# A change to a kernel

A Trainium2 kernel in raw Bass. Each change is traced through the code before it is run; then its result is given, and at the end why.

## The inputs

From the reference program:

~~~python
kernel_name = 'mk_recurrent_d1_jaxref_r4_53a5fc'
~~~

The reference program's inputs, by name, type and shape:

~~~text
L0_attn_x: float32 [1, 2048, 512]
L0_attn_Wq: float32 [512, 2048]
L0_attn_Wk: float32 [512, 2048]
L0_attn_Wv: float32 [512, 2048]
L0_attn_Wz: float32 [512, 2048]
L0_attn_Wa: float32 [512, 16]
L0_attn_Wb: float32 [512, 16]
L0_attn_conv_q_w: float32 [2048, 4]
L0_attn_conv_k_w: float32 [2048, 4]
L0_attn_conv_v_w: float32 [2048, 4]
L0_attn_norm_w: float32 [2048]
L0_attn_Wout: float32 [2048, 512]
L0_ffn_up_weight: float32 [2048, 512]
L0_ffn_down_weight: float32 [512, 2048]
L0_ffn_up_scale: float32 [2048]
L0_ffn_down_scale: float32 [512]
L0_ffn_output_scale: float32 [1]
~~~

## The kernel

This version passes the check below. Parts that the changes do not touch are left out, as marked.

~~~python
import concourse.bass as bass
from concourse import mybir
from contextlib import ExitStack
def gated_recurrent_block_kernel(
    nc: bass.Bass,
    x: bass.AP,
    wq: bass.AP,
    wk: bass.AP,
    wv: bass.AP,
    wz: bass.AP,
    wa: bass.AP,
    wb: bass.AP,
    conv_q: bass.AP,
    conv_k: bass.AP,
    conv_v: bass.AP,
    norm_w: bass.AP,
    wout: bass.AP,
    up_t: bass.AP,
    down_t: bass.AP,
    up_scale: bass.AP,
    down_scale: bass.AP,
    output_scale: bass.AP,
    masks: bass.AP,
    rope_cos: bass.AP,
    rope_sin: bass.AP,
    out: bass.AP,
):
# ... lines 28 to 31 left out
    P = 128
    S, HID = x.shape
    KT = HID // P
    HD = wq.shape[1]
    D = P
    H = HD // D
    FH = up_t.shape[1]
    FT = FH // P
    CH = 512
    G = S // CH
    BC = CH // P
    NB = S // P
    LAGS = 4
    HALO = LAGS - 1
    TAPS = 4
    BW = P + LAGS
    AB = 2 * H
    LN_EPS, RMS_EPS, NORM_FLOOR = 1e-5, 1e-6, 1e-24
    SCALE = float(D) ** -0.5
    C_ID, C_SEL, C_HALO, C_BAND, C_PER, C_WIN = 0, P, 2 * P, 3 * P, 3 * P + BW, 3 * P + BW + LAGS
    WIN = 2 * LAGS
    o_scratch = nc.dram_tensor("o_scratch", [HD, S], fp32).ap()
    rq_scratch = nc.dram_tensor("rq_scratch", [G, P + LAGS, BC], fp32).ap()
    def wait(eng, sem, count):
        if isinstance(count, int) and count <= 0:
            return
        eng.wait_ge(sem, count)
    top = ExitStack()
    with top:
        def sb(name, shape, dt=fp32, at=top):
            return at.enter_context(nc.sbuf_tensor(name, shape, dt))
        def sem(name, at=top):
            return at.enter_context(nc.semaphore(name))
        const = sb("const", [P, masks.shape[1]])
        neg_half = sb("neg_half", [P, 2 * NB])
        gap_x = sb("gap_x", [P, 16])
        x_hi = sb("x_hi", [P, KT, S], f32r)
        x_lo = sb("x_lo", [P, KT, S], f32r)
        sq_sum = sb("sq_sum", [P, S])
# ... lines 71 to 73 left out
        nw_sb = sb("nw_sb", [P, H])
# ... lines 75 to 88 left out
        def sum_squares(bank, blocks):
            for b in blocks:
                last = nc.tensor.matmul(bank[:, 2 * b:2 * b + 2], sq_sum[:, b * P:(b + 1) * P],
                                        ones[:, :], start=True, stop=True)
            return last
        ident = const[:, C_ID:C_ID + P]
        sel_own = const[:, C_SEL:C_SEL + P]
        sel_next = const[:, C_HALO:C_HALO + P]
        band = const[:, C_BAND:C_BAND + BW]
        period = const[:, C_PER:C_PER + LAGS]
# ... lines 99 to 105 stand in the diff
            gate0 = sb("gate0", [P, NB, H * LAGS], at=att)
            raw = {n: sb(f"raw_{n}", [P, KT, D], at=att) for n in "qkvz"}
            gap_w = sb("gap_w", [P, 24], at=att)
            w_hi = {n: sb(f"whi_{n}", [P, KT, D], f32r, at=att) for n in "qkvz"}
            w_lo = {n: sb(f"wlo_{n}", [P, KT, D], f32r, at=att) for n in "qkvz"}
            w_dram = {"q": wq, "k": wk, "v": wv, "z": wz}
            raw_in = {n: sem(f"raw_in_{n}", att) for n in "qkvz"}
            whi_done = {n: sem(f"whi_done_{n}", att) for n in "qkvz"}
            wlo_done = {n: sem(f"wlo_done_{n}", att) for n in "qkvz"}
            def w_slice(n, h):
                return w_dram[n].rearrange("(t p) n -> p t n", p=P)[:, :, bass.ds(h * D, D)]
            attention(nc, locals())
        ffn_and_output(nc, locals())
def attention(nc, env):
    (fp32, f32r, ALU, ACT, P, S, HID, KT, H, D, CH, G, BC, NB, LAGS, HALO, TAPS, BW, AB, SCALE, LN_EPS,
     NORM_FLOOR, WIN, sb, sem, wait) = (
# ... lines 122 to 132 stand in the diff
    NC = H * G
    HALF = D // 2
    with ExitStack() as ctx:
        cos = sb("cos", [P, S], at=ctx)
        sin = sb("sin", [P, S], at=ctx)
        y = {n: sb(f"y_{n}", [P, 2, CH], at=ctx) for n in "qkv"}
        rot = {"k": sb("rot_k", [P, S], at=ctx)}
        v_tok = sb("v_tok", [P, NB, D], at=ctx)
        coef = sb("coef", [P, 2, BC, BW], at=ctx)
        rot["q"] = sb("rot_q", [P, S + LAGS], at=ctx)
        u = {n: sb(f"u_{n}", [P, 2, CH + HALO], at=ctx) for n in "qkv"}
        swapped = {n: sb(f"swapped_{n}", [P, 2, CH], at=ctx) for n in "qk"}
# ... lines 145 to 147 left out
        rq_own = sb("rq_own", [P, LAGS, BC], at=ctx)
        gate_k = sb("gate_k", [P, G, BC, LAGS], at=ctx)
        gates = sb("gates", [P, BC, LAGS], at=ctx)
        z_act = sb("z_act", [P, 2, CH], at=ctx)
        out_sq = sb("out_sq", [P, CH], at=ctx)
# ... lines 153 to 159 stand in the diff
        homes = (flat(up_raw[:, :, :, :], 4), flat(down_raw[:, :, :, :], 4), flat(v_tok[:, :, :], 3),
                 rot["k"][:, :])
        xt = [home.rearrange("p (b d) -> p b d", b=BC) for home in homes]
        spare = flat(coef[:, :, :, :], 4)
        stats = spare[:, 0:6 * NB].rearrange("p (b n) -> p b n", b=NB)
# ... lines 165 to 167 left out
        by_act = [b for b in range(NB) if b >= AHEAD and (b - AHEAD) % 2 == 0]
        unused = y["v"]
        ab_raw, ab_hi, ab_lo = raw["z"], w_hi["z"], w_lo["z"]
        ab_t = rot["q"][0:AB, 0:S]
        ab = out_sq[:, :].rearrange("p (b n) -> p b n", b=NB)
# ... lines 173 to 180 stand in the diff
        small_in = sem("small_in", ctx)
        ab_zeroed = sem("ab_zeroed", ctx)
        root_set = sem("root_set", ctx)
        ab_in = sem("ab_in", ctx)
        stats_done = sem("stats_done", ctx)
# ... lines 186 to 203 left out
        prod_done = sem("prod_done", ctx)
        tanh_done = sem("tanh_done", ctx)
        gate_done = sem("gate_done", ctx)
        tables_in = sem("tables_in", ctx)
        cleared = sem("cleared", ctx)
# ... lines 209 to 223 left out
        rq_in = sem("rq_in", ctx)
        rq_masked = sem("rq_masked", ctx)
        rq_joined = sem("rq_joined", ctx)
        scores_done = sem("scores_done", ctx)
        gates_done = sem("gates_done", ctx)
# ... lines 229 to 234 stand in the diff
        sq_asked = sem("sq_asked", ctx)
        sq_added = sem("sq_added", ctx)
        block = ctx.enter_context(nc.Block())
        def back(h, g, k):
            h2, g2 = (h, g - k) if g >= k else (h - 1, g - k + G)
            if isinstance(h2, int) and not 0 <= h2 < H:
                return None
            return h2, g2
# ... lines 243 to 253 left out
        def is_start(h, g):
            return isinstance(h, int) and h == 0 and g == 0
        def is_tail(h, g, step):
            return isinstance(h, int) and h == H and g == step
        def is_last(h):
            return isinstance(h, int) and h >= H - 1
        def cols(g):
            return slice(g * CH, (g + 1) * CH)
        @block.sync
        def _(sp):
# ... lines 264 to 266 left out
            for b in range(BC):
                sp.dma_start(xt[0][:, b, :], x_view[:, b, :]).then_inc(x_in[b], 16)
                if b == 0:
                    sp.dma_start(const[:, :], env["masks"]).then_inc(const_in, 16)
# ... lines 271 to 274 left out
            for n in "qk":
                sp.dma_start(raw[n][:, :, :], w_slice(n, 0)).then_inc(raw_in[n], 16)
            load_x(2)
            load_x(3)
            sp.dma_start(raw["v"][:, :, :], w_slice("v", 0)).then_inc(raw_in["v"], 16)
            for n in "qkv":
                sp.dma_start(cw[n][:, :], env[f"conv_{n}"]).then_inc(small_in, 16)
            sp.dma_start(nw_sb[:, :], env["norm_w"]).then_inc(small_in, 16)
# ... lines 283 to 286 left out
            sp.dma_start(raw["z"][:, :, :], w_slice("z", 0)).then_inc(raw_in["z"], 16)
            wait(sp, turned_x, 2 * BC)
            def load_weights(n, h):
                wait(sp, wlo_done[n], h)
                sp.dma_start(raw[n][:, :, :], w_slice(n, h)).then_inc(raw_in[n], 16)
            def step(h, g):
# ... lines 293 to 299 left out
                if at := back(h, g, 1):
# ... lines 301 to 304 left out
                    sp.dma_start(rq_scratch[g1, P:P + LAGS, 0:BC - 1], own[0:LAGS, 1:BC]).then_inc(rq_stored, 16)
                    first = own[0:LAGS, 0:1] if g1 > 0 else rot["q"][0:LAGS, S:S + 1]
                    sp.dma_start(rq_scratch[(g1 - 1) % G, P:P + LAGS, BC - 1:BC], first,
# ... lines 308 to 315 left out
                if at := back(h, g, 2):
                    g2 = at[1]
                    wait(sp, rq_stored, 48 * (c if back(h, g, 1) else c - 1))
                    runs = bass.AP(tensor=rq_scratch.tensor, offset=rq_scratch[g2].offset,
                                   ap=[[LAGS * BC, P // LAGS], [0, LAGS], [1, WIN * BC]])
                    sp.dma_start(rq_win[:, g2 % 2, :, :].rearrange("p j b -> p (j b)"), runs).then_inc(rq_in, 16)
                if at := back(h, g, 3):
                    h3, g3 = at
                    wait(sp, o_done, c - 2)
                    sp.dma_start(o_scratch[bass.ds(h3 * D, D), cols(g3)], o_buf[:, g3 % 2, :]
# ... lines 326 to 332 stand in the diff
            def root_of_variance(b):
                before = len([i for i in by_act if i < b])
                if b in by_act:
                    pool.wait_ge(squares_summed, before + 1)
                    nc.gpsimd.tensor_scalar(rstd[:, b:b + 1], mean_var[:, b, 1:2], 1.0 / HID, LN_EPS,
                                            ALU.mult, ALU.add).then_inc(var_eps, 1)
                else:
                    pool.wait_ge(moments, b + 1 - before)
                    nc.gpsimd.tensor_scalar(rstd[:, b:b + 1], mean_var[:, b, 1:2], LN_EPS, None, ALU.add
                                            ).then_inc(var_eps, 1)
                pool.wait_ge(var_eps, b + 1)
                nc.gpsimd.tensor_tensor(rstd[:, b:b + 1], rstd[:, b:b + 1], neg_half[:, b:b + 1], ALU.pow
                                        ).then_inc(rstd_done, 1)
            def mean_from_sum(i):
                mean = mean_var[:, by_act[i], 0:1]
                pool.wait_ge(x_summed, i + 1)
                nc.gpsimd.tensor_scalar(mean, mean, -1.0 / HID, None, ALU.mult).then_inc(minus_mean, 1)
            nc.gpsimd.memset(neg_half[:, :], -0.5).then_inc(root_set, 1)
            nc.gpsimd.memset(ab_raw[:, :, :], 0.0).then_inc(ab_zeroed, 1)
            pool.wait_ge(root_set, 1)
            for b in range(BC):
                root_of_variance(b)
            mean_from_sum(0)
            nc.gpsimd.memset(ones[:, :], 1.0).then_inc(ones_set, 1)
# ... lines 357 to 362 stand in the diff
                                        ALU.subtract).then_inc(wlo_done[n], 1)
            for b in range(BC, NB):
                if b + 2 in by_act and b > BC:
                    mean_from_sum(by_act.index(b + 2))
                root_of_variance(b)
                if b == 2 * BC - 1:
                    pool.wait_ge(abw_hi, 1)
                    nc.gpsimd.tensor_tensor(ab_lo[:, :, :], ab_raw[:, :, :], ab_hi[:, :, :].bitcast(fp32),
                                            ALU.subtract).then_inc(abw_lo, 1)
                if b in (BC + 1, 2 * BC + 1, 3 * BC + 1):
                    split_lo("qkv"[b // BC - 1], 0)
# ... lines 374 to 380 stand in the diff
                    h1, g1 = at
                    blocks = slice(g1 * BC, (g1 + 1) * BC)
                    wait(pool, norms_done, c)
                    pool.sem_inc(norms_seen, 1)
                    nc.gpsimd.tensor_scalar(norms[:, g1 % 2, :], norms[:, g1 % 2, :], NORM_FLOOR, None, ALU.max
# ... lines 386 to 388 left out
                    nc.gpsimd.tensor_tensor(rnorm[:, g1 % 2, :], norms[:, g1 % 2, :],
                                            neg_half[:, 0:2 * BC], ALU.pow).then_inc(root_done, 1)
                    wait(pool, root_done, c)
                    if is_start(h, g - 1):
                        pool.wait_ge(gate_done, 2)
                    nc.gpsimd.tensor_tensor(
                        gate_k[:, g1, :, :], gate0[:, blocks, bass.ds(h1 * LAGS, LAGS)],
                        rnorm[:, g1 % 2, BC:2 * BC][:, :, None].broadcast_to([P, BC, LAGS]),
                        ALU.mult).then_inc(rnorm_done, 1)
                if g == 1 and back(h, g, 0) and not (isinstance(h, int) and h == 0):
# ... lines 399 to 402 left out
                if at := back(h, g, 2):
# ... lines 404 to 406 left out
                    nc.gpsimd.tensor_tensor(win, win, window[:, :, None].broadcast_to([P, WIN, BC]), ALU.mult
                                            ).then_inc(rq_masked, 1)
                    wait(pool, rq_masked, c - 1)
                    nc.gpsimd.tensor_tensor(rq_own[:, :, :], win[:, 0:LAGS, :], win[:, LAGS:WIN, :], ALU.add
                                            ).then_inc(rq_joined, 1)
                    wait(pool, rq_joined, c - 1)
                    wait(pool, rnorm_done, c - 1)
# ... lines 414 to 424 stand in the diff
        def _(act):
            def ab_out(g):
                act.wait_ge(ab_proj, g + 1)
                nc.scalar.activation(ab_t[:, g * CH:(g + 1) * CH], ab_banks[g % 2][0:AB, :], ACT.Copy
                                     ).then_inc(abt_done, 1)
            def sum_x(i):
# ... lines 431 to 434 left out
                nc.scalar.activation(unused[:, 0, :], xt[b // BC][:, b % BC, :], ACT.Copy,
                                     accum_out=mean_var[:, b, 0:1]).then_inc(x_summed, 1)
            def sum_squares_of_x(i):
# ... lines 438 to 441 left out
                nc.scalar.activation(unused[:, 1, :], xt[b // BC][:, b % BC, :], ACT.Square,
                                     bias=mean_var[:, b, 0:1], accum_out=mean_var[:, b, 1:2]
                                     ).then_inc(squares_summed, 1)
            for b in range(NB):
                if b == BC:
                    act.wait_ge(ab_in, 32)
                    nc.scalar.activation(ab_hi[:, :, :], ab_raw[:, :, :], ACT.Copy).then_inc(abw_hi, 1)
                act.wait_ge(turned_x, b + 1)
                nc.scalar.activation(x_hi[:, :, b * P:(b + 1) * P],
                                     turn_banks[b % 4].rearrange("p (t n) -> p t n", t=KT),
                                     ACT.Copy).then_inc(hi_done, 1)
# ... lines 453 to 456 left out
                if b % 3 == 2 and b // 3 < 3:
                    n = "qkv"[b // 3]
                    act.wait_ge(raw_in[n], 16)
                    nc.scalar.activation(w_hi[n][:, :, :], raw[n][:, :, :], ACT.Copy).then_inc(whi_done[n], 1)
                if b == 2 * BC + 1:
                    ab_out(0)
# ... lines 463 to 469 stand in the diff
                nc.scalar.activation(w_hi[n][:, :, :], raw[n][:, :, :], ACT.Copy).then_inc(whi_done[n], 1)
            def silu_and_tap(n, bank, h, g, c):
                wait(act, proj_done[n], c + 1)
                wait(act, conv_done[n], 3 * (c - 1))
                nc.scalar.activation(u[n][:, g % 2, HALO:], bank[:, :], ACT.Silu).then_inc(silu_done[n], 1)
# ... lines 475 to 481 left out
                if g < G - 1:
                    nc.scalar.activation(u[n][:, (g + 1) % 2, 0:HALO], bank[:, CH - HALO:CH], ACT.Silu
                                         ).then_inc(silu_done[n], 1)
                else:
                    nc.scalar.activation(u[n][:, 0, 0:HALO], rot["q"][:, S:S + HALO], ACT.Copy
                                         ).then_inc(silu_done[n], 1)
                nc.scalar.activation(y[n][:, g % 2, :], u[n][:, g % 2, 0:CH], ACT.Copy,
                                     scale=cw[n][:, bass.ds(h * TAPS, 1)]).then_inc(tap_done[n], 1)
# ... lines 490 to 493 left out
            act.wait_ge(raw_in["z"], 16)
            nc.scalar.activation(w_hi["z"][:, :, :], raw["z"][:, :, :], ACT.Copy).then_inc(whi_done["z"], 1)
            def copy_v(g1, c):
                wait(act, turned_v, c)
                wait(act, out_done, c - 3)
# ... lines 499 to 508 stand in the diff
                if at := back(h, g, 1):
                    g1 = at[1]
                    wait(act, turned_qk, c)
                    wait(act, rnorm_done, c - 2)
                    for i, bank in enumerate((bank_tqv, bank_tk)):
                        for b in range(BC):
                            block_of = bank[:, b * P:(b + 1) * P]
                            last = nc.scalar.activation(block_of, block_of, ACT.Square,
                                                        accum_out=norms[:, g1 % 2, i * BC + b:i * BC + b + 1])
                    last.then_inc(norms_done, 1)
                if front and not is_start(h, g):
                    silu_and_tap("q", bank_qv, h, g, c)
                    silu_and_tap("k", bank_kz, h, g, c)
                if back(h, g, 1) and not front:
# ... lines 523 to 540 stand in the diff
                    wait(act, o_done, c - 3)
                    bank = bank_qv if is_tail(h, g, 1) else bank_kz
# ... lines 543 to 550 stand in the diff
        @block.vector
        def _(dve):
            def moments_of(b):
                i = b - len([a for a in by_act if a < b])
                if b < BC:
                    dve.wait_ge(x_in[b], 16)
# ... lines 557 to 561 left out
            def normalize(b):
                part = xt[b // BC][:, b % BC, :]
                dve.wait_ge(rstd_done, b + 1)
                nc.vector.tensor_scalar(part, part, mean_var[:, b, 0:1], rstd[:, b:b + 1],
                                        ALU.add if b in by_act else ALU.subtract, ALU.mult
                                        ).then_inc(normed, 1)
            def x_low(b):
                dve.wait_ge(hi_done, b + 1)
                nc.vector.tensor_tensor(
                    x_lo[:, :, b * P:(b + 1) * P], turn_banks[b % 4].rearrange("p (t n) -> p t n", t=KT),
                    x_hi[:, :, b * P:(b + 1) * P].bitcast(fp32), ALU.subtract).then_inc(lo_done, 1)
# ... lines 573 to 581 left out
                    x_low(b - 4)
            def conv_tap(n, i, h, g, c):
                if i == 1:
                    wait(dve, tap_done[n], c + 1)
                else:
                    wait(dve, conv_done[n], 3 * c + i - 1)
# ... lines 588 to 593 stand in the diff
                    wait(dve, conv_done[n], 3 * c + 3)
                    wait(dve, scores_done, c - 3)
                    op = nc.vector.tensor_tensor(to, y[n][:, g % 2, :], cos[:, cols(g)], ALU.mult)
                elif i == 1:
                    wait(dve, swap_in[n][g % 2], 32 * (c // 2 + 1) if isinstance(c, int) else
                         c * 16 + (32 if g % 2 == 0 else 16))
                    op = nc.vector.tensor_tensor(sw, sw, sin[:, cols(g)], ALU.mult)
                else:
                    wait(dve, rope_done[n], 3 * c + 2)
                    op = nc.vector.tensor_tensor(to, to, sw, ALU.add)
                op.then_inc(rope_done[n], 1)
            def step(h, g):
                c = h * G + g
                if back(h, g, 0):
# ... lines 608 to 610 left out
                if is_start(h, g):
                    dve.wait_ge(ab_turned, 1)
                    nc.vector.tensor_copy(ab, bank_ab.rearrange("p (b n) -> p b n", b=NB)).then_inc(ab_done, 1)
# ... lines 614 to 616 left out
                    for r in range(LAGS):
                        nc.vector.tensor_scalar(bx[:, 0:NB, :, r], ab[:, :, H:AB], period[:, r:r + 1], None, ALU.mult
                                                ).then_inc(bx_done, 1)
                if is_start(h, g - 1):
                    for i in range(2):
                        blocks = slice(i * HALF_NB, (i + 1) * HALF_NB)
                        dve.wait_ge(picked, i + 1)
                        nc.vector.tensor_tensor(
                            gate0[:, blocks, :].rearrange("p b (h r) -> p b h r", h=H),
                            pick_banks[i].rearrange("p (b h r) -> p b h r", b=HALF_NB, h=H),
                            ab[:, blocks, 0:H][:, :, :, None].broadcast_to([P, HALF_NB, H, LAGS]),
# ... lines 628 to 639 stand in the diff
                if is_start(h, g - 1):
                    for i in range(2):
                        part = gate0[:, i * HALF_NB:(i + 1) * HALF_NB, :]
                        dve.wait_ge(tanh_done, i + 1)
                        nc.vector.tensor_scalar(part, part, 1.0, 0.5 * SCALE, ALU.add, ALU.mult
                                                ).then_inc(gate_done, 1)
                at2, at3 = back(h, g, 2), back(h, g, 3)
                if at2:
                    h2, g2 = at2
                    w = coef[:, g2 % 2, :, :]
                    wait(dve, scores_done, c - 1)
                    wait(dve, out_done, c - 2)
                    wait(dve, gates_done, c - 1)
                    nc.vector.tensor_tensor(
                        w.rearrange("p b (a r) -> p b a r", r=LAGS),
                        scores.rearrange("p b (a r) -> p b a r", r=LAGS),
                        gates[:, :, None, :].broadcast_to([P, BC, BW // LAGS, LAGS]),
# ... lines 657 to 669 stand in the diff
                                            ).then_inc(coef_done, 1)
            schedule(dve, step)
        @block.tensor
        def _(pe):
            def turn_x(b):
                pe.wait_ge(normed, b + 1)
                wait(pe, lo_done, b - 3)
                for t in range(KT):
                    last = nc.tensor.transpose(turn_banks[b % 4][:, t * P:(t + 1) * P],
                                               xt[b // BC][:, b % BC, t * P:(t + 1) * P], ident)
                last.then_inc(turned_x, 1)
            TERMS = 3 * KT
            def project_ab(g, terms=range(TERMS)):
# ... lines 683 to 686 left out
                for i in terms:
                    w, part = ((ab_hi, x_hi), (ab_lo, x_hi), (ab_hi, x_lo))[i // KT]
                    last = nc.tensor.matmul(ab_banks[g % 2], w[:, i % KT, :], part[:, i % KT, cols(g)],
                                            start=(i == 0), stop=(i == TERMS - 1))
                if terms[-1] == TERMS - 1:
                    last.then_inc(ab_proj, 1)
            def project(n, bank, h, g, c, terms=range(TERMS)):
                if terms[0] == 0:
                    wait(pe, wlo_done[n], h + 1)
                for i in terms:
                    w, part = ((w_hi, x_hi), (w_lo, x_hi), (w_hi, x_lo))[i // KT]
                    last = nc.tensor.matmul(bank[:, :], w[n][:, i % KT, :], part[:, i % KT, cols(g)],
                                            start=(i == 0), stop=(i == TERMS - 1))
                if terms[-1] == TERMS - 1:
                    last.then_inc(proj_done[n], 1)
            pe.wait_ge(const_in, 16)
            def first_q(terms):
# ... lines 704 to 710 left out
                for i in terms:
                    w, part = ((w_hi, x_hi), (w_lo, x_hi), (w_hi, x_lo))[i // KT]
                    last = nc.tensor.matmul(bank_qv[:, :], w["q"][:, i % KT, :], part[:, i % KT, cols(0)],
                                            start=(i == 0), stop=(i == TERMS - 1))
                if terms[-1] == TERMS - 1:
                    last.then_inc(proj_done["q"], 1)
            early, late = range(TERMS // 2), range(TERMS // 2, TERMS)
            for b in range(NB):
# ... lines 719 to 722 left out
                    project_ab(0, early if b == BC + 3 else late)
                elif b in (BC + 5, BC + 6):
                    project("k", bank_kz, 0, 0, 0, early if b == BC + 5 else late)
                elif b in (BC + 7, BC + 8):
                    project_ab(1, early if b == BC + 7 else late)
# ... lines 728 to 734 stand in the diff
                for b in range(BC):
                    last = nc.tensor.transpose(bank_tqv[:, b * P:(b + 1) * P],
                                               y["v"][:, g1 % 2, b * P:(b + 1) * P], ident)
                last.then_inc(turned_v, 1)
            def sum_values(g3, c):
# ... lines 740 to 754 stand in the diff
                front = back(h, g, 0)
                at1, at2, at3 = (back(h, g, k) for k in (1, 2, 3))
                if at1:
                    g1 = at1[1]
                    wait(pe, v_tok_done, c - 1)
                    wait(pe, norms_done, c - 1)
                    for n, bank in (("q", bank_tqv), ("k", bank_tk)):
                        wait(pe, conv_done[n], 3 * c)
                        for b in range(BC):
                            last = nc.tensor.transpose(bank[:, b * P:(b + 1) * P],
                                                       y[n][:, g1 % 2, b * P:(b + 1) * P], ident)
                    last.then_inc(turned_qk, 1)
                if front and not is_start(h, g):
                    wait(pe, silu_done["v"], 2 * c)
                    project("q", bank_qv, h, g, c)
                if is_start(h, g - 1):
                    pe.wait_ge(bx_done, LAGS + 1)
                    for i in range(2):
                        own = bx[:, i * HALF_NB:(i + 1) * HALF_NB, :, :].rearrange("p b h r -> p (b h r)")
                        after = bx[:, i * HALF_NB + 1:(i + 1) * HALF_NB + 1, :, :].rearrange(
                            "p b h r -> p (b h r)")
                        nc.tensor.matmul(pick_banks[i], sel_own, own, start=True, stop=False)
                        nc.tensor.matmul(pick_banks[i], sel_next, after, start=False, stop=True
                                         ).then_inc(picked, 1)
                if front and not is_start(h, g):
                    wait(pe, z_done, c - 2)
                    project("k", bank_kz, h, g, c)
                if front:
                    wait(pe, silu_done["q"], 2 * c + 2)
                    project("v", bank_qv, h, g, c)
                if is_start(h, g):
                    pe.wait_ge(abt_done, G)
                    for b in range(NB):
                        last = nc.tensor.transpose(bank_ab[:, b * AB:(b + 1) * AB], ab_t[:, b * P:(b + 1) * P],
                                                   ident[0:AB, 0:AB])
                    last.then_inc(ab_turned, 1)
                if at2 and not is_tail(h, g, 1):
                    if front:
# ... lines 793 to 798 left out
                if at3 and front:
                    sum_values(at3[1], c)
                if is_tail(h, g, 0):
# ... lines 802 to 804 left out
                if is_tail(h, g, 1):
                    pe.wait_ge(ones_set, 1)
                    pe.wait_ge(sq_added, 16 * (NC - BC + 1))
                    sum_squares(bank_tk, range(BC))
                if is_tail(h, g, 2):
                    pe.wait_ge(sq_added, 16 * (NC - BC + SQ_EARLY // BC))
                    sum_squares(bank_tk, range(BC, SQ_EARLY))
                    sum_values(at3[1], c)
                if at2:
# ... lines 814 to 818 left out
                    for b in range(BC):
                        at = (g2 * BC + b) * P
                        last = nc.tensor.matmul(scores[:, b, :], rot["k"][:, at:at + P], rot["q"][:, at:at + BW],
                                                start=True, stop=True)
                    last.then_inc(scores_done, 1)
                if is_tail(h, g, 1):
                    sum_values(at3[1], c)
            schedule(pe, step)
def ffn_and_output(nc, env):
    (fp32, f32r, ALU, ACT, P, S, HID, KT, H, D, HD, FT, CH, G, BC, NB, RMS_EPS, sb, sem, wait) = (
        env[n] for n in ("fp32", "f32r", "ALU", "ACT", "P", "S", "HID", "KT", "H", "D", "HD", "FT", "CH", "G",
                         "BC", "NB", "RMS_EPS", "sb", "sem", "wait"))
    (neg_half, x_hi, x_lo, us_sb, banks, pair, banks2, o_scratch, WG, up_raw, down_raw, up_in,
     down_in, load_ffn_weights, o_stored) = (
        env[n] for n in ("neg_half", "x_hi", "x_lo", "us_sb", "banks", "pair", "banks2",
# ... lines 834 to 839 left out
    with ExitStack() as ctx:
        gap_f = sb("gap_f", [P, 24], at=ctx)
        up_sign = sb("up_sign", [P, KT, FT * P], f32r, at=ctx)
        down_sign = sb("down_sign", [P, FT, HID], f32r, at=ctx)
        hid_hi = sb("hid_hi", [P, 2, CH], f32r, at=ctx)
        hid_lo = sb("hid_lo", [P, 2, CH], f32r, at=ctx)
        scale_row = sb("scale_row", [P, HID], at=ctx)
        relu = sb("relu", [P, 2, CH], at=ctx)
# ... lines 848 to 850 left out
        o_raw = sb("o_raw", [P, WR, CH], at=ctx)
        mean_sq = sb("mean_sq", [P, NB], at=ctx)
        rms = sb("rms", [P, NB], at=ctx)
        assert H == G * KT and HID == CH
        def wo_tile(part, a, t):
            return part[:, t, bass.ds(a * CH, CH)]
        o_hi, o_lo, y_out = hid_hi, hid_lo, g_buf
        x_res = up_raw[:, :, :, :].rearrange("p a t n -> p (a t n)").rearrange("p (b d) -> p b d", b=BC)
        g_res = down_raw[:, :, :, :].rearrange("p a t n -> p (a t n)").rearrange("p (b d) -> p b d", b=BC)
# ... lines 860 to 866 stand in the diff
        down_signed = sem("down_signed", ctx)
        up_done = sem("up_done", ctx)
        relu_done = sem("relu_done", ctx)
        hid_hi_done = sem("hid_hi_done", ctx)
        hid_lo_done = sem("hid_lo_done", ctx)
# ... lines 872 to 890 left out
        block = ctx.enter_context(nc.Block())
# ... lines 892 to 894 left out
        def out_chunks(eng, chunk):
            second, first = acc_sets[1], acc_sets[0]
# ... lines 897 to 902 left out
        def _(sp):
            def load_wout(a):
                for t in range(KT):
                    wait(sp, wo_lo_done, (a - 1) * KT + t + 1)
                    sp.dma_start(wo_raw[:, t, :], env["wout"][bass.ds((a * KT + t) * D, D), :]
                                 ).then_inc(wo_in[t], 16)
            def load_o(n, h):
                sp.dma_start(o_raw[:, h % WR, :], o_scratch[h * D:(h + 1) * D, bass.ds(n * CH, CH)]
                             ).then_inc(o_in[h % WR], 16)
            def store_g(n):
                wait(sp, g_done, (n + 1) * BC)
                sp.dma_start(g_scratch[:, bass.ds(n * BC, BC), :], g_buf[:, :, :]).then_inc(g_stored, 16)
            def store_y(n):
                for b in range(BC):
                    wait(sp, y_done, n * BC + b + 1)
                    sp.dma_start(out_view[:, bass.ds(n * BC + b, 1), :], y_out[:, b:b + 1, :]
                                 ).then_inc(y_stored, 16)
            def out_chunk(n):
                for h in range(H):
# ... lines 922 to 929 left out
                    if h == H // 2 + 4:
# ... lines 931 to 934 left out
                        sp.dma_start(x_res, x_view[:, bass.ds(n * BC, BC), :]).then_inc(x_res_in, 16)
                        sp.dma_start(g_res, g_scratch[:, bass.ds(n * BC, BC), :]).then_inc(g_res_in, 16)
# ... lines 937 to 956 left out
        def _(pool):
            pool.wait_ge(mean_done, 1)
            nc.gpsimd.tensor_tensor(rms[:, :], mean_sq[:, :], neg_half[:, 0:NB], ALU.pow).then_inc(rms_done, 1)
            for b in range(BC - 1):
                pool.wait_ge(acc_read, (2 * G - 1) * BC + b + 1)
                nc.gpsimd.tensor_tensor(y_out[:, b, :], y_out[:, b, :], x_res[:, b, :], ALU.add
                                        ).then_inc(y_done, 1)
        @block.scalar
        def _(act):
            def up_signs(i):
                act.wait_ge(up_in[i % 2], 16 * (i // 2 + 1))
                nc.scalar.activation(up_sign[:, :, i * WG * P:(i + 1) * WG * P], up_raw[:, i % 2, :, :],
# ... lines 969 to 973 left out
            def wout_hi(a, t):
                nc.scalar.activation(wo_tile(x_hi, a, t), wo_raw[:, t, :], ACT.Copy).then_inc(wo_hi_done, 1)
            def hidden(n, j, wout=None):
                i = n * FT + j
                if wout is not None:
# ... lines 979 to 985 stand in the diff
                nc.scalar.activation(hid_hi[:, j % 2, :], relu[:, j % 2, :], ACT.Copy).then_inc(hid_hi_done, 1)
                if wout is not None:
                    wout_hi(n - 1, wout)
            def silu_g(n, blocks=range(BC)):
                for b in blocks:
                    wait(act, acc_read, n * BC + b + 1)
                    nc.scalar.activation(g_buf[:, b, :], g_buf[:, b, :], ACT.Silu).then_inc(g_done, 1)
            def out_chunk(n):
                for h in range(H):
# ... lines 995 to 1003 left out
                    nc.scalar.activation(o_hi[:, h % 2, :], o_raw[:, h % WR, :], ACT.Copy).then_inc(o_hi_done, 1)
# ... lines 1005 to 1024 left out
        def _(dve):
            def wout_lo(a, t):
                wait(dve, wo_hi_done, a * KT + t + 1)
                nc.vector.tensor_tensor(wo_tile(x_lo, a, t), wo_raw[:, t, :],
                                        wo_tile(x_hi, a, t).bitcast(fp32), ALU.subtract
                                        ).then_inc(wo_lo_done, 1)
            def split_hidden(n, j):
# ... lines 1032 to 1034 left out
                nc.vector.tensor_tensor(hid_lo[:, j % 2, :], relu[:, j % 2, :],
                                        hid_hi[:, j % 2, :].bitcast(fp32), ALU.subtract
                                        ).then_inc(hid_lo_done, 1)
            def read_acc(n, blocks=range(BC)):
                wait(dve, down_done, (n + 1) * FT)
                wait(dve, g_stored, 16 * n)
                for b in blocks:
                    nc.vector.tensor_tensor(g_buf[:, b, :], acc[b], scale_row[:, :], ALU.mult
                                            ).then_inc(acc_read, 1)
            def finish(n, b, sums, last=False):
                if last:
# ... lines 1046 to 1052 left out
                nc.vector.scalar_tensor_tensor(
                    y_out[:, b, :], sums[b], rms[:, bass.ds(n * BC + b, 1)], g_res[:, b, :],
                    ALU.mult, ALU.mult).then_inc(acc_read, 1)
                if last and b < BC - 1:
                    return
                wait(dve, acc_read, (G + n) * BC + b + 1)
                if last:
                    dve.wait_ge(y_done, NB - 1)
                nc.vector.tensor_tensor(y_out[:, b, :], y_out[:, b, :], x_res[:, b, :], ALU.add
# ... lines 1062 to 1081 left out
            nc.vector.tensor_scalar(scale_row[:, :], scale_row[:, :], out_scale[:, 0:1], None, ALU.mult
                                    ).then_inc(scaled, 1)
            dve.wait_ge(sq_total, 1)
            nc.vector.tensor_scalar(
                mean_sq[:, :], bank_sq[:, 0:2 * NB].rearrange("p (b r) -> p b r", r=2)[:, :, 0],
                1.0 / HD, RMS_EPS, ALU.mult, ALU.add).then_inc(mean_done, 1)
# ... lines 1088 to 1098 left out
            for b in range(BC):
                finish(G - 1, b, acc_sets[(G - 1) % 2], last=True)
        @block.tensor
        def _(pe):
            def up(n, j):
                i = n * FT + j
                if is_first(n):
                    wait(pe, up_signed, j // WG + 1)
# ... lines 1107 to 1113 stand in the diff
            def down(n, j):
                if is_first(n):
                    wait(pe, down_signed, j // WG + 1)
                wait(pe, hid_lo_done, n * FT + j + 1)
                for b in range(BC):
                    if j == 0 and is_first(n) and b == 3:
# ... lines 1120 to 1122 left out
                    for part in (hid_hi, hid_lo):
                        last = nc.tensor.matmul(acc[b], part[:, j % 2, b * P:(b + 1) * P],
                                                down_sign[:, j, :], start=(j == 0 and part is hid_hi),
                                                stop=(j == FT - 1 and part is hid_lo))
                last.then_inc(down_done, 1)
# ... lines 1128 to 1134 left out
            def project(h, b, sums):
                for k, (part, w) in enumerate(((o_hi, x_hi), (o_lo, x_hi), (o_hi, x_lo))):
                    last = nc.tensor.matmul(sums[b], part[:, h % 2, b * P:(b + 1) * P],
                                            wo_tile(w, h // KT, h % KT),
                                            start=(h == 0 and k == 0), stop=(h == H - 1 and k == 2))
                return last
            def out_chunk(n, sums, sums_before):
                is_final = isinstance(n, int) and n == G - 1
                for h in range(H - 2 if is_final else H):
# ... lines 1144 to 1146 left out
                    for b in range(BC):
# ... lines 1148 to 1151 left out
                        last = project(h, b, sums)
                    last.then_inc(proj_used, 1)
                if is_final:
                    for b, h in ((0, H - 2), (1, H - 2), (0, H - 1), (1, H - 1),
                                 (2, H - 2), (2, H - 1), (3, H - 2), (3, H - 1)):
                        wait(pe, o_lo_done, n * H + h + 1)
                        last = project(h, b, sums)
                        if h == H - 1:
                            last.then_inc(last_done, 1)
# ... lines 1161 to 1167 left out
def shape_constants(seq, head, lags):
# ... lines 1169 to 1171 left out
    after = own + 128
    band = np.arange(128 + lags)[None, :] - p[:, None]
    masks = np.concatenate([
# ... lines 1175 to 1177 left out
        (band >= 0) & (band < lags),
# ... lines 1179 to 1223 left out
~~~

## The check

Each version is built for the chip and then run in the instruction-level simulator with its race detector on. The run must end, and the outputs must be finite and agree with the reference within bounds. A version can fail by a data race, a semaphore race, a deadlock, NaN or inf, wrong values, a read of memory that it has not written, or a refusal by the build. The simulator fills memory that was never written with NaN and refuses most reads of bytes that still belong to an earlier tile.

## Change 1, to the kernel above

~~~diff
--- before.py
+++ after.py
@@ -99,7 +99,8 @@
         window = const[:, C_WIN:C_WIN + WIN]
         banks = [top.enter_context(nc.psum_tensor(f"bank{i}", [P, 512], fp32)) for i in range(4)]
         pair = top.enter_context(nc.psum_tensor("bank45", [P, 1024], fp32))
-        banks2 = [top.enter_context(nc.psum_tensor(f"bank{i}", [P, 512], fp32)) for i in (6, 7)]
+        halves = top.enter_context(nc.psum_tensor("bank67", [P, 1024], fp32))
+        banks2 = [halves[:, 0:512], halves[:, 512:1024]]
         att = ExitStack()
         with att:
             cw = {n: sb(f"cw_{n}", [P, H * TAPS], at=att) for n in "qkv"}
@@ -122,11 +123,11 @@
         env[n] for n in ("fp32", "f32r", "ALU", "ACT", "P", "S", "HID", "KT", "H", "D", "CH", "G", "BC", "NB",
                          "LAGS", "HALO", "TAPS", "BW", "AB", "SCALE", "LN_EPS", "NORM_FLOOR", "WIN", "sb",
                          "sem", "wait"))
-    (const, neg_half, x_hi, x_lo, sq_sum, ident, sel_own, sel_next, band, period, window, banks, pair, banks2, cw,
+    (const, neg_half, x_hi, x_lo, sq_sum, ident, sel_own, sel_next, band, period, window, banks, pair, banks2, halves, cw,
      gate0, raw, w_hi, w_lo, raw_in, whi_done, wlo_done, w_slice, nw_sb, us_sb, o_scratch, up_raw, down_raw, ones,
      ones_set, o_stored, rq_scratch) = (
         env[n] for n in ("const", "neg_half", "x_hi", "x_lo", "sq_sum", "ident", "sel_own", "sel_next", "band",
-                         "period", "window", "banks", "pair", "banks2", "cw", "gate0", "raw", "w_hi", "w_lo", "raw_in",
+                         "period", "window", "banks", "pair", "banks2", "halves", "cw", "gate0", "raw", "w_hi", "w_lo", "raw_in",
                          "whi_done", "wlo_done", "w_slice", "nw_sb", "us_sb", "o_scratch", "up_raw",
                          "down_raw", "ones", "ones_set", "o_stored", "rq_scratch"))
     sum_squares, SQ_EARLY = env["sum_squares"], env["SQ_EARLY"]
@@ -153,7 +154,10 @@
         o_buf = sb("o_buf", [P, 2, CH], at=ctx)
         bank_qv, bank_kz = banks[0], banks[1]
         bank_tqv, bank_tk = banks[2], banks[3]
-        bank_out = banks2[0]
+        HALF_CH = CH // 2
+        two = halves[:, :].rearrange("p (a n) -> p a n", a=2)
+        out_sums, out_begin, out_spill = two[:, :, 0:HALF_CH], two[:, :, 0:LAGS], two[:, :, HALF_CH:HALF_CH + LAGS]
+        carry = sb("carry", [P, 2 * G + 1, LAGS], at=ctx)
         scores = pair[:, :].rearrange("p (b n) -> p b n", b=BC)[:, :, 0:BW]
         def flat(t, dims):
             return t if dims == 2 else t.rearrange("p a b -> p (a b)" if dims == 3 else "p a b c -> p (a b c)")
@@ -173,8 +177,8 @@
         bx = flat(v_tok[:, :, :], 3)[:, 0:(NB + 1) * H * LAGS].rearrange(
             "p (b h r) -> p b h r", b=NB + 1, h=H)
         turn_banks = (banks[2][:, :], banks[3][:, :], pair[:, 0:CH], pair[:, CH:2 * CH])
-        ab_banks = (banks2[0][:, :], banks2[1][:, :])
-        bank_ab, pick_banks = pair[:, 0:CH], (pair[:, CH:2 * CH], banks2[0][:, :])
+        ab_banks = (banks2[0], banks2[1])
+        bank_ab, pick_banks = pair[:, 0:CH], (pair[:, CH:2 * CH], banks2[0])
         HALF_NB = NB // 2
         const_in = sem("const_in", ctx)
         x_in = [sem(f"x_in{i}", ctx) for i in range(BC + G - 1)]
@@ -229,6 +233,8 @@
         gated = sem("gated", ctx)
         coef_done = sem("coef_done", ctx)
         out_done = sem("out_done", ctx)
+        spill_saved = sem("spill_saved", ctx)
+        out_joined = sem("out_joined", ctx)
         out_sq_done = sem("out_sq_done", ctx)
         z_done = sem("z_done", ctx)
         o_done = sem("o_done", ctx)
@@ -326,7 +332,7 @@
                                  ).then_inc(o_stored[g3 % 2], 16)
             for i in range(2):
                 env["load_ffn_weights"](sp, i)
-            sp.wait_ge(cleared, 5)
+            sp.wait_ge(cleared, 6)
             schedule(sp, step)
         @block.gpsimd
         def _(pool):
@@ -357,6 +363,7 @@
             for n in "qkv":
                 nc.gpsimd.memset(u[n][:, 0, 0:HALO], 0.0).then_inc(cleared, 1)
             nc.gpsimd.memset(rot["q"][:, S:S + LAGS], 0.0).then_inc(cleared, 1)
+            nc.gpsimd.memset(carry[:, 0, :], 0.0).then_inc(cleared, 1)
             def split_lo(n, h):
                 wait(pool, whi_done[n], h + 1)
                 nc.gpsimd.tensor_tensor(w_lo[n][:, :, :], raw[n][:, :, :], w_hi[n][:, :, :].bitcast(fp32),
@@ -374,7 +381,7 @@
             nc.gpsimd.memset(sq_sum[:, :], 0.0).then_inc(cleared, 1)
             split_lo("z", 0)
             pool.wait_ge(const_in, 16)
-            pool.wait_ge(cleared, 5)
+            pool.wait_ge(cleared, 6)
             def step(h, g):
                 c = h * G + g
                 if at := back(h, g, 1):
@@ -414,11 +421,14 @@
                     wait(pool, gated, c - 2)
                     nc.gpsimd.tensor_tensor(gates[:, :, :], rq_own[:, :, :].rearrange("p r b -> p b r"),
                                             gate_k[:, g2, :, :], ALU.mult).then_inc(gates_done, 1)
-                if at := back(h, g, 3):
-                    g3 = at[1]
-                    wait(pool, out_sq_done, c - 2)
+                front = back(h, g, 0)
+                for k in (4, 3):
+                    at = back(h, g, k)
+                    if not at or (front and k == 3) or (not front and k == 4 and not is_tail(h, g, 0)):
+                        continue
+                    wait(pool, out_sq_done, c - k + 1)
                     pool.sem_inc(sq_asked, 1)
-                    nc.gpsimd.dma_start(sq_sum[:, cols(g3)], out_sq[:, :], accum_op=ALU.add
+                    nc.gpsimd.dma_start(sq_sum[:, cols(at[1])], out_sq[:, :], accum_op=ALU.add
                                         ).then_inc(sq_added, 16)
             schedule(pool, step)
         @block.scalar
@@ -463,7 +473,7 @@
                 if b == 3 * BC + 2:
                     ab_out(1)
             act.wait_ge(small_in, 16 * 5)
-            act.wait_ge(cleared, 5)
+            act.wait_ge(cleared, 6)
             def split_hi(n, h, c):
                 wait(act, raw_in[n], 16 * (h + 1))
                 wait(act, proj_done[n], c + 1)
@@ -499,10 +509,16 @@
                 nc.scalar.activation(v_tok[:, g1 * BC:(g1 + 1) * BC, :],
                                      bank_tqv[:, :].rearrange("p (b d) -> p b d", b=BC),
                                      ACT.Copy).then_inc(v_tok_done, 1)
-            def square_out(c):
+            def save_spill(g3, c):
                 wait(act, out_done, c - 2)
-                wait(act, sq_added, 16 * (c - 3))
-                nc.scalar.activation(out_sq[:, :], bank_out[:, :], ACT.Square).then_inc(out_sq_done, 1)
+                wait(act, out_joined, c - 3)
+                nc.scalar.activation(carry[:, 2 * g3 + 1:2 * g3 + 3, :], out_spill, ACT.Copy
+                                     ).then_inc(spill_saved, 1)
+            def square_out(c, k):
+                wait(act, out_joined, c - k + 1)
+                wait(act, sq_added, 16 * (c - k))
+                nc.scalar.activation(out_sq[:, :].rearrange("p (a n) -> p a n", a=2), out_sums, ACT.Square
+                                     ).then_inc(out_sq_done, 1)
             def step(h, g):
                 c = h * G + g
                 front = back(h, g, 0)
@@ -523,18 +539,13 @@
                     copy_v(back(h, g, 1)[1], c)
                 if g == 3 and not is_last(h):
                     split_hi("q", h + 1, c)
+                if back(h, g, 4) and (front or is_tail(h, g, 0)):
+                    square_out(c, 4)
                 if front:
                     silu_and_tap("v", bank_qv, h, g, c)
                 if g == 3 and not is_last(h):
                     split_hi("k", h + 1, c)
                     split_hi("v", h + 1, c)
-                if back(h, g, 3) and not front:
-                    square_out(c)
-                if is_start(h, g - 1):
-                    for i in range(2):
-                        part = gate0[:, i * HALF_NB:(i + 1) * HALF_NB, :]
-                        act.wait_ge(prod_done, i + 1)
-                        nc.scalar.activation(part, part, ACT.Tanh, scale=0.5).then_inc(tanh_done, 1)
                 if at := back(h, g, 2):
                     g2 = at[1]
                     wait(act, proj_done["z"], c - 1)
@@ -543,8 +554,15 @@
                     nc.scalar.activation(z_act[:, g2 % 2, :], bank[:, :], ACT.Silu).then_inc(z_done, 1)
                 if back(h, g, 1) and front:
                     copy_v(back(h, g, 1)[1], c)
-                if back(h, g, 3) and front:
-                    square_out(c)
+                if is_start(h, g - 1):
+                    for i in range(2):
+                        part = gate0[:, i * HALF_NB:(i + 1) * HALF_NB, :]
+                        act.wait_ge(prod_done, i + 1)
+                        nc.scalar.activation(part, part, ACT.Tanh, scale=0.5).then_inc(tanh_done, 1)
+                if at := back(h, g, 3):
+                    save_spill(at[1], c)
+                    if not front:
+                        square_out(c, 3)
                 if g == 1 and front and not (isinstance(h, int) and h == 0):
                     split_hi("z", h, c - 2)
             schedule(act, step)
@@ -588,6 +606,10 @@
                 nc.vector.scalar_tensor_tensor(
                     y[n][:, g % 2, :], u[n][:, g % 2, i:i + CH], cw[n][:, bass.ds(h * TAPS + i, 1)],
                     y[n][:, g % 2, :], ALU.mult, ALU.add).then_inc(conv_done[n], 1)
+            def join_out(g3, c):
+                wait(dve, spill_saved, c - 2)
+                nc.vector.tensor_tensor(out_begin, out_begin, carry[:, 2 * g3:2 * g3 + 2, :], ALU.add
+                                        ).then_inc(out_joined, 1)
             def rope(n, i, g, c):
                 to, sw = rot[n][:, cols(g)], swapped[n][:, g % 2, :]
                 if i == 0:
@@ -628,12 +650,16 @@
                             ALU.mult).then_inc(prod_done, 1)
                 if is_start(h, g):
                     dve.wait_ge(tables_in, 32)
+                if back(h, g, 3) and not back(h, g, 0):
+                    join_out(back(h, g, 3)[1], c)
                 if back(h, g, 0):
                     rope("q", 0, g, c)
                     rope("k", 0, g, c)
                     conv_tap("v", 1, h, g, c)
                     conv_tap("v", 2, h, g, c)
                     conv_tap("v", 3, h, g, c)
+                    if back(h, g, 3):
+                        join_out(back(h, g, 3)[1], c)
                     for i in (1, 2):
                         rope("q", i, g, c)
                         rope("k", i, g, c)
@@ -657,13 +683,13 @@
                         ALU.mult).then_inc(gated, 1)
                 if at3:
                     h3, g3 = at3
-                    wait(dve, out_sq_done, c - 2)
                     wait(dve, z_done, c - 2)
                     wait(dve, o_stored[g3 % 2], 16 * ((c - 3) // 2) if isinstance(c, int) else
                          8 * (c - 3) - (8 if g3 % 2 else 0))
-                    nc.vector.scalar_tensor_tensor(o_buf[:, g3 % 2, :], bank_out[:, :],
-                                                   nw_sb[:, bass.ds(h3, 1)], z_act[:, g3 % 2, :],
-                                                   ALU.mult, ALU.mult).then_inc(o_done, 1)
+                    nc.vector.scalar_tensor_tensor(
+                        o_buf[:, g3 % 2, :].rearrange("p (a n) -> p a n", a=2), out_sums,
+                        nw_sb[:, bass.ds(h3, 1)], z_act[:, g3 % 2, :].rearrange("p (a n) -> p a n", a=2),
+                        ALU.mult, ALU.mult).then_inc(o_done, 1)
                 if at2:
                     wait(dve, gated, c - 1)
                     nc.vector.tensor_tensor(w, w, band[:, None, :].broadcast_to([P, BC, BW]), ALU.mult
@@ -728,7 +754,7 @@
                 elif b in (BC + 9, BC + 10):
                     project_ab(2, early if b == BC + 9 else late)
             project_ab(3)
-            pe.wait_ge(cleared, 5)
+            pe.wait_ge(cleared, 6)
             def turn_v(g1, c):
                 wait(pe, norms_done, c)
                 wait(pe, conv_done["v"], 3 * c)
@@ -740,15 +766,12 @@
                 wait(pe, coef_done, c - 2)
                 wait(pe, v_tok_done, c - 2)
                 wait(pe, o_done, c - 3)
-                if g3 > 0:
-                    nc.tensor.matmul(bank_out[:, 0:LAGS], v_tok[:, g3 * BC - 1, :],
-                                     coef[:, (g3 - 1) % 2, BC - 1, P:BW], start=True, stop=False,
-                                     skip_group_check=True)
+                wait(pe, out_sq_done, c - 3)
                 for b in range(BC):
-                    width = BW if b < BC - 1 else P
-                    last = nc.tensor.matmul(bank_out[:, b * P:b * P + width], v_tok[:, g3 * BC + b, :],
-                                            coef[:, g3 % 2, b, 0:width], start=(b == 0 and g3 == 0),
-                                            stop=(b == BC - 1), skip_group_check=True)
+                    at = b % 2 * P
+                    last = nc.tensor.matmul(two[:, b // 2, at:at + BW], v_tok[:, g3 * BC + b, :],
+                                            coef[:, g3 % 2, b, :], start=(b % 2 == 0),
+                                            stop=(b % 2 == 1), skip_group_check=True)
                 last.then_inc(out_done, 1)
             def step(h, g):
                 c = h * G + g
@@ -860,7 +883,7 @@
         up_banks = banks2
         bank_sq = banks[3]
         acc = [bank[:, :] for bank in banks]
-        acc_sets = ([pair[:, 0:512], pair[:, 512:1024], banks2[0][:, :], banks2[1][:, :]], acc)
+        acc_sets = ([pair[:, 0:512], pair[:, 512:1024], banks2[0], banks2[1]], acc)
         scale_in = sem("scale_in", ctx)
         scaled = sem("scaled", ctx)
         up_signed = sem("up_signed", ctx)
@@ -979,7 +1002,7 @@
                     wait(act, wo_in[wout], 16 * n)
                 wait(act, up_done, i + 1)
                 wait(act, hid_lo_done, i - 1)
-                nc.scalar.activation(relu[:, j % 2, :], up_banks[j % 2][:, :], ACT.Relu,
+                nc.scalar.activation(relu[:, j % 2, :], up_banks[j % 2], ACT.Relu,
                                      scale=us_sb[:, j:j + 1]).then_inc(relu_done, 1)
                 wait(act, relu_done, i + 1)
                 wait(act, down_done, i - 1)
@@ -1107,7 +1130,7 @@
                 wait(pe, relu_done, i - 1)
                 for k in range(2 * KT):
                     part, t = (x_hi, x_lo)[k // KT], k % KT
-                    last = nc.tensor.matmul(up_banks[j % 2][:, :], up_sign[:, t, j * P:(j + 1) * P],
+                    last = nc.tensor.matmul(up_banks[j % 2], up_sign[:, t, j * P:(j + 1) * P],
                                             part[:, t, bass.ds(n * CH, CH)],
                                             start=(k == 0), stop=(k == 2 * KT - 1))
                 last.then_inc(up_done, 1)
~~~

### Trace

1. The diff in order.
 - Banks 6 and 7 become one PSUM tensor `halves` [P, 1024]; `banks2` becomes two slices. `halves` is passed on.
 - Views `two`, `out_sums`, `out_begin`, `out_spill`, and a new SBUF buffer `carry` [P, 9, 4].
 - `ab_banks` and `pick_banks` lose `[:, :]`. New semaphores `spill_saved`, `out_joined`.
 - Pool clears `carry[:, 0, :]`; every `cleared` wait goes 5 to 6.
 - Pool's accumulating DMA into `sq_sum` moves to lag 4 while `front`, with lags 4 and 3 at tail 0.
 - ACT: `save_spill`, `square_out(c, k)`, and the Tanh block moved later.
 - DVE: `join_out` added; the output multiply loses `wait(dve, out_sq_done, c - 2)`.
 - PE: `sum_values` writes two banks and drops the carried matmul; it gains `out_sq_done, c - 3`.
 - FFN: spelling of the bank slices only.

2. Geometry of the sums. CH = 512, P = 128, LAGS = 4, BW = 132, HALF_CH = 256, G = 4. Block 0 writes bank 6 columns 0:132 with start; block 1 writes 128:260 without start. Columns 128:132 have their bits set and accumulate; 132:260 had theirs cleared and are overwritten. Blocks 2 and 3 do the same in bank 7. Each output stays within one 512-column bank. `out_spill` is 256:260 of each bank, which was written. The shapes hold.

3. Does the carry reach the right half? Item g3 saves its two spills in carry slots 2*g3+1 and 2*g3+2. The join adds slots 2*g3 and 2*g3+1 to banks 6 and 7. For g3=0, slot 0 is the cleared zero. For g3=1, slots 2 and 3 are the previous group's second spill and its own first one. For g3=3, the save writes slots 7 and 8 of 9. Values agree with the removed `v_tok[:, g3 * BC - 1, :]` term, apart from rounding.

4. The `cleared` count: three `u` memsets, `rot["q"]`, `carry` and `sq_sum` make 6. The waits on SP, Pool, ACT and PE say 6. Closed.

5. PE reuse of the banks. At step c, item c-3 needs item c-4 fully read. `o_done, c - 3` and `out_sq_done, c - 3` each reach item c-4, and the square follows its join through `out_joined`. The save precedes the join through `spill_saved`. Reuse is guarded.

6. Can the new lag deadlock? ACT at step c waits `out_joined, c - 3`, which DVE gave in step c-1, and `sq_added, 16 * (c - 4)`, which Pool gave in step c-1. PE then gets `out_sq_done` c-3, ACT saves, DVE joins. No cycle in the front steps. At tail 0, ACT's `copy_v` stands before `square_out(c, 4)`, so PE's `turn_v` must precede its sum; those PE lines are left out. Tail 0 asks Pool for k=4 then k=3, matching ACT's order. PE's later `16 * (NC - BC + 1)` is item NC-4, count NC-3. It matches.

7. The moved Tanh. At c=1 `copy_v` now runs before it and writes `v_tok`, where `bx` lives. PE's pick matmuls reading `bx` are issued before turning v, and `copy_v` waits `turned_v`. `ab` in `out_sq` is read by DVE at c=1, and the first square is now at c=4. No clobber appears.

8. Operands of the join: `out_begin` is fp32 PSUM, the second input is SBUF, and the output is fp32 PSUM. Only one tensor input is from PSUM, so this is legal. `carry` adds 144 bytes per partition; the total cannot be formed from the printed lines.

9. Who orders the join before the output multiply? DVE's `join_out` writes columns 0:4 of banks 6 and 7 and increments `out_joined`. The multiply reads `out_sums`, which contains those columns. Its waits are `z_done, c - 2` and `o_stored[g3 % 2]`. Neither mentions `out_joined`. The removed `out_sq_done, c - 2` would have covered this, because the square waits for the join.

10. Does another wait cover it by accident? In a front step the ropes follow the join, and `wait(dve, rope_done[n], 3 * c + 2)` waits for a DVE instruction issued after it, which may shield the pair. At tail 2, c = NC+2: `back(H, 2, 2)` gives (H, 0), so `at2` is None, and `back(h, g, 0)` is None. DVE's printed work is `join_out`, then directly the multiply. `z_done` c-2 = NC is the z of item NC-1, done in tail 1. `o_stored` asks for the store of item NC-3, issued earlier. Neither follows this join. The Trainium skill's VectorE page says the DRAIN does not make a same-engine read-after-write safe and that a semaphore (or an intervening op) is needed. The kernel itself obeys this elsewhere: `wait(dve, gated, c - 1)` before reusing `w`, `wait(dve, acc_read, ...)` before rereading `y_out`. This pair has nothing between, so it is a write and a read of the same PSUM bytes that nothing orders.

11. ACT against DVE on the same banks. At tail 2 ACT runs `square_out(c, 3)` once `out_joined` reaches c-2, and DVE's multiply is free at the same moment. Both read banks 6 and 7 on all partitions. The Trainium skill's PSUM page states that two engines on one bank and quadrant collide, reads against reads included. Formerly `out_sq_done, c - 2` put the DVE read after the ACT read. In front steps ACT's square for item c-3 in step c+1 waits for the join, `sq_added` of the item before, and PE results; no printed wait reaches that item's `o_done`. This is a second unordered pair.

12. FFN slices: `up_banks[j % 2]` and `acc_sets` keep the same [P, 512] extents. `sum_squares` still writes bank 3. Nothing changes there.

13. Weighing. Arithmetic, carry indices, counts and reuse of the banks hold. The missing wait between `join_out` and the multiply is certain in the static tail, and the same removed line leaves ACT and DVE reading banks 6 and 7 together. Both are unordered accesses to PSUM; the first needs no special rule about two readers. The possible tail-0 ordering trouble rests on unseen lines and ranks below. The forecast is a data race report.

Verdict before the run: it fails with a data race (chance of passing: 10 in 100).

### Result

The version failed with a data race.

~~~text
PsumBankConflict: PSUM bank conflict (core 0): Activation READ(bank67) and the earlier DVE READ(bank67) both use PSUM bank 6, partitions 0-31, and nothing orders them: the earlier instruction is DVE instruction #127 and engine Activation is only synchronized with DVE instructions through #121.
Prior Instruction I-2121 : DVE TensorScalarPtr wait:S[z_done]>=1 out=[dt.float32@o_buf_set:[[1024, 128], [1, 512]]] in=[dt.float32@bank67_set:[[1024, 128], [512, 2], [1, 256]], dt.float32@nw_sb_set:[[16, 128], [1, 1]], dt.float32@z_act_set:[[1024, 128], [1, 512]]] op0=AluOpType.mult reverse0=False op1=AluOpType.mult reverse1=False apply_transpose=False is_tensor_scalar_addr=False is_scalar_tensor_tensor=True is_tensor_tensor_scan=False negate_second_output=False  update:S[o_done]++1
Current Instruction I-1180 : ACT Activation wait:S[out_joined]>=1 out=[dt.float32@out_sq_set:[[512, 128], [1, 512]]] in=[dt.float32@bank67_set:[[1024, 128], [512, 2], [1, 256]], 0, 1, 0] func=ActivationFunctionType.Square  update:S[out_sq_done]++1
~~~

## Trying a fix

Step 11 found this pair: DVE #127, the multiply that waits `z_done` >= 1, and the Square waiting `out_joined` >= 1 are both item 0's, unordered in bank67. The Square needs its item's `o_done`. Step 9's join and multiply need `out_joined` `c - 2`.

~~~diff
--- before.py
+++ after.py
@@ -517,4 +517,5 @@
             def square_out(c, k):
                 wait(act, out_joined, c - k + 1)
+                wait(act, o_done, c - k + 1)
                 wait(act, sq_added, 16 * (c - k))
                 nc.scalar.activation(out_sq[:, :].rearrange("p (a n) -> p a n", a=2), out_sums, ACT.Square
@@ -684,4 +685,5 @@
                 if at3:
                     h3, g3 = at3
+                    wait(dve, out_joined, c - 2)
                     wait(dve, z_done, c - 2)
                     wait(dve, o_stored[g3 % 2], 16 * ((c - 3) // 2) if isinstance(c, int) else
~~~

Join, multiply and Square of one item now run in that order. With k = 4 the wait asks for `o_done` `c - 3`, which DVE gave one step earlier; with k = 3 the multiply of the same step needs nothing from that Square, so no cycle is seen. Step 5's waits still hold PE back. The risks are left-out waits in the tail steps, the unprinted SBUF total and a fault that the first one hid; they weigh less. Chance of passing: 84 in 100.

The patched version passed the check.

The run confirms that the two waits together pass; no chip ran the patched version. The patch cures the fault and keeps the halves, the carry and the lag-4 square. An item's Square can no longer overlap its multiply, which the bank rule requires. In `square_out`, `wait(act, out_joined, c - k + 1)` is now covered by `o_done` and could go. The DVE wait was not tested alone, so the run does not prove its need.

## Why change 1 failed

The rule is in the message and in the Trainium skill's PSUM page: two engines on one bank and quadrant need an order, two reads included. Before the change, `wait(dve, out_sq_done, c - 2)` supplied it, with the square first. `out_joined` cannot replace it, since DVE raises it before the multiply.

A chip is exposed too. The page measures ScalarE and VectorE reads overlapping on one bank and quadrant as raising `PSUM_COLLISION` and mostly returning wrong data. At tail 2 no wait orders ACT's square, which waits for the join and the previous `sq_added`, against DVE's multiply, which comes right after the join in DVE's program. This was not run on a chip.

The trace in hindsight. The forecast was right. Step 11 decided it: it names the ACT square and DVE multiply on banks 6 and 7, front steps included, and the removed wait that had ordered them.

Step 13 leads with the join and multiply pair, "certain in the static tail". The reported pair is step 11's, met at item 0 with ACT in step c=4, long before tail 2.

The same-engine gap of steps 9 and 10 is supported by the code and the VectorE page, but no run showed it by itself. The patched version closes it with `wait(dve, out_joined, c - 2)`. Steps 6 and 7 lean partly on left-out PE lines. The patched version keeps that tail-0 order and the moved Tanh, so in the simulator those doubts close.

To carry over. When a change removes a wait between two engines' accesses to one PSUM bank and quadrant, look for another wait, new or kept, that orders those accesses in either direction, even if both only read. A semaphore raised by an earlier instruction on the other engine does not cover that engine's later read.
